# A change to a kernel

A Trainium2 kernel in raw Bass. Each change is traced through the code before it is run; then its result is given, and at the end why.

## The inputs

From the reference program:

~~~python
kernel_name = 'mk_gnn_ffn_d2_gnn_r8_ddf2d8'
~~~

The reference program's inputs, by name, type and shape:

~~~text
x: float32 [1250, 512]
src: int32 [21250]
dst: int32 [21250]
L0_gnn_Wl0: float32 [512, 512]
L0_gnn_bl0: float32 [512]
L0_gnn_Wr0: float32 [512, 512]
L0_gnn_Wl1: float32 [512, 512]
L0_gnn_bl1: float32 [512]
L0_gnn_Wr1: float32 [512, 512]
L0_ffn_w_q: float32 [512, 512]
L0_ffn_keys: float32 [8, 256, 2, 32]
L0_ffn_weight_down_embed: float32 [8192, 512]
L0_ffn_weight_up_embed: float32 [8192, 512]
L1_gnn_W1: float32 [512, 512]
L1_gnn_b1: float32 [512]
L1_gnn_W2: float32 [512, 512]
L1_gnn_b2: float32 [512]
L1_ffn_r_w1: float32 [512, 128]
L1_ffn_r_b1: float32 [128]
L1_ffn_r_w2: float32 [128, 3]
L1_ffn_r_b2: float32 [3]
L1_ffn_wq0: float32 [512, 512]
L1_ffn_wk0: float32 [512, 512]
L1_ffn_wv0: float32 [512, 512]
L1_ffn_wo0: float32 [512, 512]
L1_ffn_wq1: float32 [512, 512]
L1_ffn_wk1: float32 [512, 256]
L1_ffn_wv1: float32 [512, 256]
L1_ffn_wo1: float32 [512, 512]
L1_ffn_wq2: float32 [512, 512]
L1_ffn_wk2: float32 [512, 64]
L1_ffn_wv2: float32 [512, 64]
L1_ffn_wo2: float32 [512, 512]
~~~

## The kernel

This version passes the check below. Parts that the changes do not touch are left out, as marked.

~~~python
from contextlib import ExitStack
import concourse.bass as bass
from concourse import mybir
FP32 = mybir.dt.float32
BF16 = mybir.dt.bfloat16
FP16 = mybir.dt.float16
I32 = mybir.dt.int32
U32 = mybir.dt.uint32
ALU = mybir.AluOpType
ACT = mybir.ActivationFunctionType
X = mybir.AxisListType.X
NODES, D = 1250, 512
ROWS = 125
TILES = NODES // ROWS
FC = D // 128
EDGES = 21250
EROWS = 125
PER = 5
GROUPS = EDGES // (EROWS * PER)
WIN = 46
SLOTS = TILES + 1
WINDOWS = -(-NODES // WIN)
ADJ_W = NODES + WIN
OH_W = NODES + 3
HEADS, DKEY, KEYS, TOPK = 8, 32, 256, 16
GRID = TOPK * TOPK
DHEAD = 64
LN_EPS = 1e-5
BN_SCALE = float(1.0 / (1.0 + 1e-5) ** 0.5)
REPLACED = -3.0e38
TAKEN = -1.0e38
FREE = 1
GELU_A, GELU_C = 0.044715, 0.7978845608028654
KV_OPTS = (8, 4, 1)
SC = [(0, 512), (512, 1024), (1024, NODES)]
TB = [(0, 4), (4, 8), (8, TILES)]
def build(nc, a, out):
    ctx = ExitStack()
    with ctx:
        def sb(name, shape, dt=FP32):
            return ctx.enter_context(nc.sbuf_tensor(name, shape, dt))
        def sem(name):
            return ctx.enter_context(nc.semaphore(name))
        ds = bass.ds
# ... lines 45 to 47 left out
        xs = sb("xs", [128, TILES, D])
        wA = sb("wA", [128, FC, D])
        wB = sb("wB", [128, FC, D])
        wC = sb("wC", [128, FC, D])
        wD = sb("wD", [128, FC, D])
        wdT = sb("wdT", [128, FC, GRID])
        wu = sb("wu", [128, 2, D])
        sim = sb("sim", [128, HEADS, KEYS])
        grid = sb("grid", [128, HEADS, GRID])
        left = sb("left", [128, HEADS, GRID])
        row = sb("row", [128, D])
        colA = sb("colA", [128, FC, ROWS])
        colB = sb("colB", [128, FC, ROWS])
# ... lines 61 to 93 left out
        nmax = sb("nmax", [128, HEADS])
        psum_p = sb("psum_p", [128, HEADS])
        rinv = sb("rinv", [128, HEADS])
        ps = ctx.enter_context(nc.psum_tensor("ps", [128, 8, 512], FP32))
        xsf = xs[:, :, :].rearrange("p t n -> p (t n)")
        EG = EROWS * PER
# ... lines 100 to 119 left out
        def words(t):
            return t[:, :, :].rearrange("p a b -> p (a b)")
# ... lines 122 to 126 left out
        adjf = adj[:, :, :].rearrange("p a b -> p (a b)")
        vals = adjf[:, 0:TILES * D].rearrange("p (t n) -> p t n", n=D)
        probs = [adjf[0:ROWS, 5120 + 1250 * i:6370 + 1250 * i] for i in range(2)]
        probT = [adjf[0:ROWS, 7620 + 1250 * i:8870 + 1250 * i].rearrange("p (t n) -> p t n", n=ROWS) for i in range(2)]
        attn = adjf[0:ROWS, 10120:10632]
        outs = adjf[0:ROWS, 10632:11144]
        regAf = regA[:, :, :].rearrange("p t n -> p (t n)")
        keyT = regAf[:, 0:FC * NODES].rearrange("p (c n) -> p c n", n=NODES)
        x4T = regBf[:, 0:FC * NODES].rearrange("p (c n) -> p c n", n=NODES)
        rw1 = wdT[:, :, 0:128]
        def cols(bank):
            return ps[:, bank, 0:FC * ROWS].rearrange("p (c n) -> p c n", n=ROWS)
        psAgg, psTr, psQ = cols(0), cols(1), cols(3)
        psOut = ps[0:ROWS, 2, :]
# ... lines 141 to 146 left out
        def psS(i, c):
            return ps[0:ROWS, 3 * i + c, 0:SC[c][1] - SC[c][0]]
        def psSall(i):
            return ps[0:ROWS, 3 * i:3 * i + 3, :].rearrange("p a b -> p (a b)")[:, 0:NODES]
        psPT = ps[0:ROWS, 6, :]
        psPV = ps[0:ROWS, 7, :]
# ... lines 153 to 224 left out
        n_aggT = sem("n_aggT")
# ... lines 226 to 228 left out
        x3_done = sem("x3_done")
# ... lines 230 to 232 left out
        x4_tr = sem("x4_tr")
        x4_trT = sem("x4_trT")
# ... lines 235 to 242 left out
        kv_arrived = sem("kv_arrived")
        kv_ready = sem("kv_ready")
        qo_arrived = sem("qo_arrived")
        qo_ready = sem("qo_ready")
        k_cols = sem("k_cols")
        k_k = sem("k_k")
        k_kS = sem("k_kS")
        k_v = sem("k_v")
        k_vS = sem("k_vS")
        a_cols = sem("a_cols")
        a_q = sem("a_q")
        a_qT = sem("a_qT")
        a_s = sem("a_s")
        a_max = sem("a_max")
        a_exp = sem("a_exp")
        a_pt = sem("a_pt")
        a_ptS = sem("a_ptS")
        a_ptS2 = sem("a_ptS2")
        a_pv = sem("a_pv")
        a_dve = sem("a_dve")
        a_norm = sem("a_norm")
        a_otr = sem("a_otr")
        a_oT = sem("a_oT")
        a_o = sem("a_o")
        a_out = sem("a_out")
        stored = sem("stored")
        out_free = sem("out_free")
        FREED = (
# ... lines 271 to 273 left out
            n_aggT, x3_done, x4_tr, x4_trT, k_kS, k_v, k_vS, a_pt, a_ptS, a_ptS2,
            a_exp, a_o, a_out, out_free)
        block = ctx.enter_context(nc.Block())
        def w_view(ap):
            return ap.rearrange("(f p) n -> p f n", p=128)
        @block.sync
        def _(sp):
            sp.dma_start(src_i, a["src"].rearrange("(g e) -> g e", e=EG)).then_inc(edges_in, 16)
            sp.dma_start(dst_i, a["dst"].rearrange("(g e) -> g e", e=EG)).then_inc(edges_in, 16)
            sp.dma_start(regA[0:ROWS, :, :], a["x"].rearrange("(t p) n -> p t n", p=ROWS)).then_inc(x_in, 16)
            for freed in FREED:
                sp.sem_inc(freed, FREE)
            sp.dma_start(wA[:, :, :], w_view(a["Wl0T"])).then_inc(sage0_in, 16)
            sp.dma_start(wB[:, :, :], w_view(a["Wr0T"])).then_inc(sage0_in, 16)
            for i, n in enumerate(("bl0", "bl1", "b2")):
                sp.dma_start(biases[32 * i:32 * i + 1, :], a[n].rearrange("(o n) -> o n", o=1)).then_inc(bias_in, 16)
            sp.dma_start(wC[:, :, :], w_view(a["Wl1T"])).then_inc(sage1_in, 16)
            sp.dma_start(wD[:, :, :], w_view(a["Wr1T"])).then_inc(sage1_in, 16)
            sp.dma_start(wdT[:, :, :], w_view(a["wdT"][:, 0:GRID])).then_inc(expert_in, 16)
            sp.dma_start(wu[:, :, :], a["wu"][0:GRID, :].rearrange("(e p) n -> p e n", p=128)).then_inc(expert_in, 16)
            sp.dma_start(b1c[:, :], a["b1c"]).then_inc(b1_in, 16)
            sp.dma_start(rb1[:, :], a["rb1"].rearrange("(p o) -> p o", o=1)).then_inc(b1_in, 16)
            sp.dma_start(rw2[:, :], a["rw2"]).then_inc(b1_in, 16)
            sp.dma_start(rb2[:, :], a["rb2"].rearrange("(o n) -> o n", o=1)).then_inc(b1_in, 16)
            sp.wait_ge(s0_dense, TILES + FREE)
            sp.dma_start(wA[:, :, :], w_view(a["wq"])).then_inc(peer_in, 16)
            sp.wait_ge(keys_zero, 1)
            for h in range(HEADS):
                b = h % 4
                sp.dma_start(keyb[32 * b:32 * b + 32, h // 4, KEYS * b:KEYS * b + KEYS],
                             a["keysT"][0, h]).then_inc(peer_in, 16)
            with sp.Fori(0, TILES) as t:
                sp.wait_ge(x1_norm, t + FREE)
                sp.dma_start(xres[0:ROWS, :], a["x"].rearrange("(t p) n -> p t n", p=ROWS)[:, ds(t, 1), :]
                             ).then_inc(x_again, 16)
            sp.wait_ge(s1_dense, TILES + FREE)
            sp.dma_start(wC[:, :, :], w_view(a["W1"])).then_inc(gin_in, 16)
            sp.dma_start(wD[:, :, :], w_view(a["W2"])).then_inc(gin_in, 16)
            sp.wait_ge(f_hid, TILES + FREE)
            sp.dma_start(rw1, w_view(a["rw1"])).then_inc(router_in, 16)
            sp.wait_ge(r_sel, 1)
            sel = sp.value_load(seli[0:1, 0:1], min_val=0, max_val=2)
            for i, n_kv in enumerate(KV_OPTS):
                reps = HEADS // n_kv
                with sp.If(sel == i):
                    for w, n in ((wA, "wk"), (wB, "wv")):
                        for f in range(FC):
                            for r in range(reps):
                                dst = w[:, f, :].rearrange("p (k r d) -> p k r d", r=reps, d=DHEAD)[:, :, r, :]
                                sp.dma_start(dst, w_view(a[f"{n}{i}"])[:, f, :].rearrange("p (k d) -> p k d", d=DHEAD)
                                             ).then_inc(kv_arrived, 16)
                    sp.wait_ge(n_dense, TILES)
                    sp.dma_start(wC[:, :, :], w_view(a[f"wq{i}"])).then_inc(qo_arrived, 16)
                    sp.dma_start(wD[:, :, :], w_view(a[f"wo{i}"])).then_inc(qo_arrived, 16)
                    sp.wait_ge(kv_arrived, 16 * 2 * reps * FC)
            sp.sem_inc(kv_ready, 1)
            sp.wait_ge(qo_arrived, 32)
            sp.sem_inc(qo_ready, 1)
            with sp.Fori(0, TILES) as t:
                sp.wait_ge(a_out, t + 1 + FREE)
                sp.dma_start(out.rearrange("(t p) n -> p t n", p=ROWS)[:, ds(t, 1), :], outs).then_inc(stored, 16)
                sp.wait_ge(stored, 16 * t + 16)
                sp.sem_inc(out_free, 1)
            sp.wait_ge(stored, 16 * TILES)
        @block.gpsimd
        def _(g):
            nc.gpsimd.memset(ident[:, :], 0.0).then_inc(consts_set, 1)
            nc.gpsimd.memset(nhalf[:, :], -0.5).then_inc(consts_set, 1)
            nc.gpsimd.memset(ones_b[:, :], 1.0).then_inc(consts_set, 1)
            nc.gpsimd.memset(ones_r[:, :], 1.0).then_inc(consts_set, 1)
            g.wait_ge(consts_set, 4)
            nc.gpsimd.affine_select(out=ident[:, :], in_=ident[:, :], compare_op=ALU.not_equal, fill=1.0, base=0,
# ... lines 346 to 348 left out
            nc.gpsimd.iota(iota_w, pattern=[[1, WIN]], base=0, channel_multiplier=0,
                           allow_small_or_imprecise_dtypes=True).then_inc(iotas_set, 1)
            nc.gpsimd.memset(adjf, 0.0).then_inc(adj_zero, 1)
            def inv_std(n, dve_sem, dve_at, sem_out, b):
                g.wait_ge(dve_sem, dve_at)
                g.nop(nofuse=True)
                nc.gpsimd.tensor_scalar(rstd[0:ROWS, b:b + 1], mv[0:ROWS, b, 1:2], LN_EPS, None, ALU.add
                                        ).then_inc(sem_out, 1)
                g.wait_ge(sem_out, n + 1)
                nc.gpsimd.tensor_tensor(rstd[0:ROWS, b:b + 1], rstd[0:ROWS, b:b + 1], nhalf[0:ROWS, 0:1], ALU.pow
                                        ).then_inc(sem_out, 1)
# ... lines 360 to 413 left out
            def coefficients(t):
                g.wait_ge(b_pS, t + 1 + FREE)
                g.wait_ge(g_done, t + 1 + FREE)
                nc.gpsimd.tensor_tensor(coef[:, :], coef[:, :], gelu[:, :], ALU.mult).then_inc(b_coef, 1)
            def residual2(t):
                g.wait_ge(b_upS, t + 1 + FREE)
                nc.gpsimd.tensor_tensor(xs[0:ROWS, ds(t, 1), :], xs[0:ROWS, ds(t, 1), :], ups[0:ROWS, :].unsqueeze(1),
                                        ALU.add).then_inc(x2_done, 1)
# ... lines 422 to 452 left out
            with g.Fori(0, TILES) as t:
                g.wait_ge(x4_trT, TILES + FREE)
                g.wait_ge(k_v, t + FREE)
                g.nop(nofuse=True)
                nc.gpsimd.tensor_copy(colB[:, :, :], x4T[:, :, ds(t * ROWS, ROWS)]).then_inc(k_cols, 1)
            g.wait_ge(k_v, TILES + FREE)
            with g.Fori(0, TILES) as t:
                g.wait_ge(a_o, t + FREE)
                g.nop(nofuse=True)
                nc.gpsimd.tensor_copy(colB[:, :, :], x4T[:, :, ds(t * ROWS, ROWS)]).then_inc(a_cols, 1)
        @block.scalar
        def _(act):
            with act.Fori(0, TILES) as t:
                act.wait_ge(s0_tr, t + 1 + FREE)
                act.wait_ge(s0_dense, t + FREE)
                nc.scalar.copy(colB[:, :, :], psTr).then_inc(s0_trT, 1)
                act.wait_ge(s0_dense, t + 1 + FREE)
                nc.scalar.activation(regB[0:ROWS, ds(t, 1), :], psOut.unsqueeze(1), ACT.Relu).then_inc(s0_out, 1)
            def rows_T(t):
                act.wait_ge(s1_tr, t + 1)
                act.wait_ge(f_q, t + FREE)
                nc.scalar.copy(colB[:, :, :], psTr).then_inc(s1_trT, 1)
            def front(t):
                act.wait_ge(f_tr, t + 1 + FREE)
# ... lines 477 to 528 left out
            def x4_T(t):
                act.wait_ge(x4_tr, t + 1 + FREE)
                nc.scalar.copy(x4T[:, :, ds(t * ROWS, ROWS)], psTr).then_inc(x4_trT, 1)
# ... lines 532 to 544 left out
            act.wait_ge(r_hid, 1)
            nc.scalar.activation(hidr[:, :], psE[:, 0:1], ACT.Relu, bias=rb1[:, 0:1]).then_inc(r_hidS, 1)
            act.wait_ge(r_dve, 2)
            nc.scalar.activation(rt[0:1, 8:11], rt[0:1, 0:3], ACT.Exp, bias=rt[0:1, 4:5],
                                 accum_out=rt[0:1, 12:13]).then_inc(r_exp, 1)
            with act.Fori(0, TILES) as t:
                act.wait_ge(k_k, t + 1)
                nc.scalar.copy(keyT[:, :, ds(t * ROWS, ROWS)], psQ).then_inc(k_kS, 1)
            with act.Fori(0, TILES) as t:
                act.wait_ge(a_q, t + 1)
                nc.scalar.mul(colA[:, :, :], cols(6), DHEAD ** -0.5).then_inc(a_qT, 1)
                for h in range(HEADS):
                    if h >= 1:
                        act.wait_ge(a_pt, 3 * HEADS * t + 3 * h + FREE)
                        nc.scalar.copy(probT[(h - 1) % 2][:, 8:10, :],
                                       psPT[:, 0:2 * ROWS].rearrange("p (t n) -> p t n", n=ROWS)).then_inc(a_ptS2, 1)
                    act.wait_ge(a_max, HEADS * t + h + 1)
                    nc.scalar.activation(probs[h % 2], psSall(h % 2), ACT.Exp, bias=nmax[0:ROWS, h:h + 1],
                                         accum_out=psum_p[0:ROWS, h:h + 1]).then_inc(a_exp, 1)
                act.wait_ge(a_pt, 3 * HEADS * (t + 1) + FREE)
                nc.scalar.copy(probT[(HEADS - 1) % 2][:, 8:10, :],
                               psPT[:, 0:2 * ROWS].rearrange("p (t n) -> p t n", n=ROWS)).then_inc(a_ptS2, 1)
                act.wait_ge(a_otr, t + 1)
                nc.scalar.copy(colB[:, :, :], cols(6)).then_inc(a_oT, 1)
        @block.vector
        def _(v):
# ... lines 571 to 575 left out
            v.wait_ge(edge_dve, 3)
            nc.vector.tensor_scalar(rel_f, dst_f, bm[:, 0:1], None, ALU.subtract).then_inc(edge_dve, 1)
            v.wait_ge(edge_dve, 4)
            nc.vector.tensor_reduce(bm[:, 1:2], rel_f, X, ALU.max).then_inc(edge_dve, 1)
            v.wait_ge(edge_cols, 1)
            nc.vector.tensor_copy(src_c.rearrange("p g j -> p j g"),
# ... lines 582 to 674 left out
            def mean_T2(t):
                v.wait_ge(f_hid, t + FREE)
                mean_T(t, s1_agg, s1_dense, s1_aggT)
# ... lines 678 to 799 left out
            v.wait_ge(r_dve, 1)
            nc.vector.tensor_reduce(rt[0:1, 4:5], rt[0:1, 0:3], X, ALU.max, negate=True).then_inc(r_dve, 1)
            v.wait_ge(r_exp, 1)
            nc.vector.reciprocal(rt[0:1, 13:14], rt[0:1, 12:13]).then_inc(r_dve, 1)
            v.wait_ge(r_dve, 3)
            nc.vector.tensor_scalar(rt[0:1, 16:19], rt[0:1, 8:11], rt[0:1, 13:14], None, ALU.mult).then_inc(r_dve, 1)
            v.wait_ge(r_dve, 4)
            nc.vector.tensor_reduce(rt[0:1, 20:21], rt[0:1, 16:19], X, ALU.max).then_inc(r_dve, 1)
            v.wait_ge(r_dve, 5)
            nc.vector.tensor_scalar(rt[0:1, 24:27], rt[0:1, 16:19], rt[0:1, 20:21], None, ALU.is_lt).then_inc(r_dve, 1)
            v.wait_ge(r_dve, 6)
            nc.vector.tensor_scalar(rt[0:1, 28:29], rt[0:1, 25:26], 1.0, None, ALU.add).then_inc(r_dve, 1)
            v.wait_ge(r_dve, 7)
            nc.vector.tensor_tensor(seli[0:1, 0:1], rt[0:1, 28:29], rt[0:1, 24:25], ALU.mult).then_inc(r_sel, 1)
            with v.Fori(0, TILES) as t:
                v.wait_ge(k_v, t + 1 + FREE)
                nc.vector.tensor_copy(vals[0:ROWS, ds(t, 1), :], psOut.unsqueeze(1)).then_inc(k_vS, 1)
            def probs_T(t, h, c):
                lo, hi = TB[c]
                v.wait_ge(a_pt, 3 * HEADS * t + 3 * h + c + 1 + FREE)
                nc.vector.tensor_copy(probT[h % 2][:, lo:hi, :],
                                      psPT[:, 0:(hi - lo) * ROWS].rearrange("p (t n) -> p t n", n=ROWS)
                                      ).then_inc(a_ptS, 1)
            with v.Fori(0, TILES) as t:
                for h in range(HEADS):
                    if h >= 1:
                        probs_T(t, h - 1, 0)
                        probs_T(t, h - 1, 1)
                    v.wait_ge(a_s, HEADS * t + h + 1)
                    v.wait_ge(a_exp, HEADS * t + FREE)
                    nc.vector.tensor_reduce(nmax[0:ROWS, h:h + 1], psSall(h % 2), X, ALU.max, negate=True
                                            ).then_inc(a_max, 1)
                probs_T(t, HEADS - 1, 0)
                probs_T(t, HEADS - 1, 1)
                v.wait_ge(a_exp, HEADS * t + HEADS + FREE)
                nc.vector.reciprocal(rinv[0:ROWS, :], psum_p[0:ROWS, :]).then_inc(a_dve, 1)
                v.wait_ge(a_dve, t + 1)
                v.wait_ge(a_pv, HEADS * (t + 1))
                nc.vector.tensor_tensor(attn.rearrange("p (h d) -> p h d", d=DHEAD), psPV.rearrange("p (h d) -> p h d", d=DHEAD),
                                        rinv[0:ROWS, :].unsqueeze(2).broadcast_to([ROWS, HEADS, DHEAD]),
                                        ALU.mult).then_inc(a_norm, 1)
                v.wait_ge(a_o, t + 1 + FREE)
                v.wait_ge(out_free, t + FREE)
                nc.vector.tensor_tensor(outs.unsqueeze(1), ps[0:ROWS, 7, :].unsqueeze(1), xs[0:ROWS, ds(t, 1), :], ALU.add
                                        ).then_inc(a_out, 1)
        @block.tensor
        def _(pe):
# ... lines 847 to 855 left out
            tr(psE[0:1, 2 * PER * GROUPS:(2 * PER + 1) * GROUPS], bm[:, 0:1], idg)
            tr(psE[0:1, (2 * PER + 1) * GROUPS:(2 * PER + 2) * GROUPS], bm[:, 1:2], idg).then_inc(edge_cols, 1)
            def count(b, ohs):
                for t in range(TILES):
# ... lines 860 to 885 left out
            def transpose4(o, x):
                for f in range(FC):
                    last = tr(o[:, f, :], x[:, 128 * f:128 * f + 128], idr)
                return last
            def to_rows(o, lhs, w, start=True, stop=True):
                for f in range(FC):
                    last = mm(o, lhs[:, f, :], w[:, f, :], start=start and f == 0, stop=stop and f == FC - 1)
                return last
            def to_cols(o, w, rhs):
                for c in range(o.shape[1]):
                    for f in range(FC):
                        last = mm(o[:, c, :], w[:, f, 128 * c:128 * c + 128], rhs[:, f, :],
                                  start=f == 0, stop=f == FC - 1)
                return last
            def bias(o, i, stop):
                return mm(o, ones_r[32 * i:32 * i + 1, :], biases[32 * i:32 * i + 1, :], start=False, stop=stop)
# ... lines 902 to 970 left out
            def gin(t):
                pe.wait_ge(n_aggT, t + FREE)
                aggregate(t, regA).then_inc(n_agg, 1)
# ... lines 974 to 1000 left out
            pe.wait_ge(r_hidS, 1)
            mm(psE[0:1, 4:7], hidr[:, :], rw2[:, :], start=True, stop=True).then_inc(r_logit, 1)
            pe.wait_ge(kv_ready, 1)
            with pe.Fori(0, TILES) as t:
                pe.wait_ge(k_cols, t + 1)
                pe.wait_ge(k_kS, t + FREE)
                to_cols(psQ, wA, colB).then_inc(k_k, 1)
                pe.wait_ge(k_vS, t + FREE)
                to_rows(psOut, colB, wB).then_inc(k_v, 1)
            pe.wait_ge(qo_ready, 1)
            pe.wait_ge(k_kS, TILES + FREE)
            pe.wait_ge(k_vS, TILES + FREE)
            def score(t, h, c):
                r = slice(64 * (h % 2), 64 * (h % 2) + 64)
                if c == 0 and h >= 2:
                    pe.wait_ge(a_exp, HEADS * t + h - 1 + FREE)
                last = mm(psS(h % 2, c), colA[r, h // 2, :], keyT[r, h // 2, SC[c][0]:SC[c][1]], start=True, stop=True)
                if c == 2:
                    last.then_inc(a_s, 1)
            def prob_tr(t, h, c):
                lo, hi = TB[c]
                pe.wait_ge(a_exp, HEADS * t + h + 1 + FREE)
                if c == 0:
                    pe.wait_ge(a_ptS2, HEADS * t + h + FREE)
                else:
                    pe.wait_ge(a_ptS, 2 * HEADS * t + 2 * h + c + FREE)
                for k in range(lo, hi):
                    last = tr(psPT[:, ROWS * (k - lo):ROWS * (k - lo + 1)], probs[h % 2][:, ROWS * k:ROWS * (k + 1)], idr)
                last.then_inc(a_pt, 1)
            def prob_v(t, h):
                pe.wait_ge(a_ptS, 2 * HEADS * t + 2 * h + 2 + FREE)
                pe.wait_ge(a_ptS2, HEADS * t + h + 1 + FREE)
                for k in range(TILES):
                    last = mm(psPV[:, DHEAD * h:DHEAD * (h + 1)], probT[h % 2][:, k, :],
                              vals[0:ROWS, k, DHEAD * h:DHEAD * (h + 1)], start=k == 0, stop=k == TILES - 1)
                last.then_inc(a_pv, 1)
            with pe.Fori(0, TILES) as t:
                pe.wait_ge(a_cols, t + 1)
                pe.wait_ge(a_out, t + FREE)
                to_cols(cols(6), wC, colB).then_inc(a_q, 1)
                pe.wait_ge(a_qT, t + 1)
                for c in range(3):
                    score(t, 0, c)
                for h in range(HEADS):
                    for c in range(3):
                        if h + 1 < HEADS:
                            score(t, h + 1, c)
                        prob_tr(t, h, c)
                    if h >= 1:
                        prob_v(t, h - 1)
                prob_v(t, HEADS - 1)
                pe.wait_ge(a_norm, t + 1)
                transpose4(cols(6), attn).then_inc(a_otr, 1)
                pe.wait_ge(a_oT, t + 1)
                to_rows(ps[0:ROWS, 7, :], colB, wD).then_inc(a_o, 1)
def kernel(x, src, dst, L0_gnn_Wl0, L0_gnn_bl0, L0_gnn_Wr0, L0_gnn_Wl1, L0_gnn_bl1, L0_gnn_Wr1, L0_ffn_w_q,
# ... lines 1057 to 1073 left out
    for name, value in given.items():
        v = np.ascontiguousarray(value)
        arrays[f"in_{name}"] = v
        aps[name] = nc.dram_tensor(f"in_{name}", v.shape, mybir.dt.from_np(v.dtype), kind="ExternalInput").ap()
    out = nc.dram_tensor("out_x", (NODES, D), FP32, kind="ExternalOutput").ap()
# ... lines 1079 to 1082 left out
~~~

## The check

Each version is built for the chip and then run in the instruction-level simulator with its race detector on. The run must end, and the outputs must be finite and agree with the reference within bounds. A version can fail by a data race, a semaphore race, a deadlock, NaN or inf, wrong values, a read of memory that it has not written, or a refusal by the build. The simulator fills memory that was never written with NaN and refuses most reads of bytes that still belong to an earlier tile.

## Change 1, to the kernel above

~~~diff
--- before.py
+++ after.py
@@ -32,7 +32,7 @@
 FREE = 1
 GELU_A, GELU_C = 0.044715, 0.7978845608028654
 KV_OPTS = (8, 4, 1)
-SC = [(0, 512), (512, 1024), (1024, NODES)]
+SC = [[(0, 512), (512, 1024), (1024, NODES)], [(0, 286), (286, 798), (798, NODES)]]
 TB = [(0, 4), (4, 8), (8, TILES)]
 def build(nc, a, out):
     ctx = ExitStack()
@@ -52,9 +52,10 @@
         wD = sb("wD", [128, FC, D])
         wdT = sb("wdT", [128, FC, GRID])
         wu = sb("wu", [128, 2, D])
-        sim = sb("sim", [128, HEADS, KEYS])
-        grid = sb("grid", [128, HEADS, GRID])
-        left = sb("left", [128, HEADS, GRID])
+        work = sb("work", [128, 3, HEADS, KEYS])
+        sim = work[:, 0, :, :]
+        grid = work[:, 1, :, :]
+        left = work[:, 2, :, :]
         row = sb("row", [128, D])
         colA = sb("colA", [128, FC, ROWS])
         colB = sb("colB", [128, FC, ROWS])
@@ -118,20 +119,25 @@
             "p (b j w) -> p b j w", b=2, j=PER)
         iota_n = regBf[0:EROWS, 3500:3500 + 640].bitcast(FP16)[:, 0:OH_W]
         def words(t):
-            return t[:, :, :].rearrange("p a b -> p (a b)")
+            return t.rearrange("p a b -> p (a b)")
         oh_src = [[oh_src0[:, j, :] for j in range(PER)],
                   [words((sim, sim, grid, grid, left)[j])[0:EROWS, 640 * (j % 2):640 * (j % 2) + 640].bitcast(BF16)[:, 0:OH_W]
                    for j in range(PER)]]
         rdeg = adj[:, TILES, 0:NODES]
         keyb = wB[:, :, :].rearrange("p a b -> p (a b)").rearrange("p (c n) -> p c n", c=2)
         adjf = adj[:, :, :].rearrange("p a b -> p (a b)")
-        vals = adjf[:, 0:TILES * D].rearrange("p (t n) -> p t n", n=D)
-        probs = [adjf[0:ROWS, 5120 + 1250 * i:6370 + 1250 * i] for i in range(2)]
-        probT = [adjf[0:ROWS, 7620 + 1250 * i:8870 + 1250 * i].rearrange("p (t n) -> p t n", n=ROWS) for i in range(2)]
-        attn = adjf[0:ROWS, 10120:10632]
-        outs = adjf[0:ROWS, 10632:11144]
+        key_h = adjf[:, 0:5000].bitcast(FP16).rearrange("p (h n) -> p h n", n=NODES)
+        key_l = adjf[:, 5000:10000].bitcast(FP16).rearrange("p (h n) -> p h n", n=NODES)
+        probs = [adjf[0:ROWS, 10000 + 1250 * i:11250 + 1250 * i] for i in range(2)]
+        cross = adjf[:, 10000:12500].bitcast(FP16).rearrange("p (c n) -> p c n", n=NODES)
+        attn = adjf[0:ROWS, 12500:13012]
+        outs = adjf[0:ROWS, 13012:13524]
+        vals = work[:, :, :, :].rearrange("p a b c -> p (a b c)")[0:ROWS, 0:TILES * D].bitcast(FP16).rearrange(
+            "p (t s n) -> p t s n", s=2, n=D)
+        probT = [w[0:ROWS, :, :].rearrange("p a b -> p (a b)")[:, 0:1250].bitcast(FP16).rearrange(
+            "p (s t n) -> p s t n", s=2, n=ROWS) for w in (wA, wB)]
         regAf = regA[:, :, :].rearrange("p t n -> p (t n)")
-        keyT = regAf[:, 0:FC * NODES].rearrange("p (c n) -> p c n", n=NODES)
+        query = regAf[:, 0:5000].bitcast(FP16).rearrange("p (h n) -> p h n", n=NODES)
         x4T = regBf[:, 0:FC * NODES].rearrange("p (c n) -> p c n", n=NODES)
         rw1 = wdT[:, :, 0:128]
         def cols(bank):
@@ -144,11 +150,10 @@
         psUp = ps[0:ROWS, 7, :]
         psAdj = [ps[:, i, 0:SLOTS * WIN].rearrange("p (s w) -> p s w", w=WIN) for i in range(2)]
         psE = ps[:, 2, :]
-        def psS(i, c):
-            return ps[0:ROWS, 3 * i + c, 0:SC[c][1] - SC[c][0]]
-        def psSall(i):
-            return ps[0:ROWS, 3 * i:3 * i + 3, :].rearrange("p a b -> p (a b)")[:, 0:NODES]
-        psPT = ps[0:ROWS, 6, :]
+        psf = ps[0:ROWS, :, :].rearrange("p a b -> p (a b)")
+        def psScore(i):
+            return psf[:, NODES * i:NODES * (i + 1)]
+        psTP = [ps[0:ROWS, 5 + i, :] for i in range(2)]
         psPV = ps[0:ROWS, 7, :]
         x_in = sem("x_in")
         edges_in = sem("edges_in")
@@ -246,34 +251,64 @@
         qo_ready = sem("qo_ready")
         k_cols = sem("k_cols")
         k_k = sem("k_k")
-        k_kS = sem("k_kS")
+        k_high = sem("k_high")
+        k_low = sem("k_low")
+        k_q = sem("k_q")
+        q_high = sem("q_high")
+        q_low = sem("q_low")
         k_v = sem("k_v")
-        k_vS = sem("k_vS")
-        a_cols = sem("a_cols")
-        a_q = sem("a_q")
-        a_qT = sem("a_qT")
-        a_s = sem("a_s")
+        v_high = sem("v_high")
+        v_low = sem("v_low")
+        crossed = sem("crossed")
+        a_score = sem("a_score")
         a_max = sem("a_max")
         a_exp = sem("a_exp")
-        a_pt = sem("a_pt")
-        a_ptS = sem("a_ptS")
-        a_ptS2 = sem("a_ptS2")
+        a_tr = sem("a_tr")
+        tr_act = sem("tr_act")
+        tr_dve = sem("tr_dve")
         a_pv = sem("a_pv")
-        a_dve = sem("a_dve")
+        a_inv = sem("a_inv")
         a_norm = sem("a_norm")
-        a_otr = sem("a_otr")
-        a_oT = sem("a_oT")
-        a_o = sem("a_o")
-        a_out = sem("a_out")
         stored = sem("stored")
         out_free = sem("out_free")
         FREED = (
             adj_added, s0_aggT, s0_tr, s0_trT, s0_dense, s0_out, s1_aggT, s1_dense,
             x1_norm, f_tr, f_trT, f_q, f_qT, f_simS, f_hid, f_hidT, p_top, p_grid,
             p_exp, p_weight, p_diag, b_p, b_pS, b_up, b_upS, g_done, x2_done,
-            n_aggT, x3_done, x4_tr, x4_trT, k_kS, k_v, k_vS, a_pt, a_ptS, a_ptS2,
-            a_exp, a_o, a_out, out_free)
+            n_aggT, x3_done, x4_tr, x4_trT, k_high, k_low, q_high, q_low, k_v, v_high, v_low,
+            tr_dve, out_free)
         block = ctx.enter_context(nc.Block())
+        def turns(t, h):
+            out_ = ["probs"] * 3 if (h >= 2 or not first(t)) and (not last_(t) or h < 2) else []
+            if not first(t) and h == 3:
+                out_ = out_ + ["attnT"]
+            if not first(t) and h == 4:
+                out_ = out_ + ["out"]
+            return out_
+        def first(t):
+            return isinstance(t, int) and t == 0
+        def last_(t):
+            return isinstance(t, int) and t == TILES
+        def turn(t, h, n):
+            kinds = [k for h_ in range(HEADS) for k in turns(1, h_)]
+            if first(t):
+                at, base = sum(len(turns(0, h_)) for h_ in range(h)) + n, 0
+                kinds = ["probs"] * (3 * HEADS - 6)
+                act = dve = max(at - 1, 0)
+                return at, at, act, dve
+            at = sum(len(turns(1, h_)) for h_ in range(h)) + n
+            if last_(t):
+                at = sum(len(turns(TILES, h_)) for h_ in range(h)) + n
+                kinds = [k for h_ in range(HEADS) for k in turns(TILES, h_)]
+            seq = ["probs", "probs"] + kinds
+            act = sum(k != "out" for k in seq[:at + 1]) - 2
+            dve = sum(k != "attnT" for k in seq[:at + 1]) - 2
+            n0, a0 = 3 * HEADS - 6, 3 * HEADS - 6
+            return at, n0 + (t - 1) * (3 * HEADS + 2) + at, a0 + (t - 1) * (3 * HEADS + 1) + act, \
+                a0 + (t - 1) * (3 * HEADS + 1) + dve
+        def OUT_DVE(t):
+            seq = [k for h_ in range(5) for k in turns(1, h_)]
+            return 3 * HEADS - 6 + t * (3 * HEADS + 1) + sum(k != "attnT" for k in seq)
         def w_view(ap):
             return ap.rearrange("(f p) n -> p f n", p=128)
         @block.sync
@@ -318,19 +353,33 @@
                 with sp.If(sel == i):
                     for w, n in ((wA, "wk"), (wB, "wv")):
                         for f in range(FC):
-                            for r in range(reps):
-                                dst = w[:, f, :].rearrange("p (k r d) -> p k r d", r=reps, d=DHEAD)[:, :, r, :]
-                                sp.dma_start(dst, w_view(a[f"{n}{i}"])[:, f, :].rearrange("p (k d) -> p k d", d=DHEAD)
-                                             ).then_inc(kv_arrived, 16)
+                            dst = w[:, f, :].rearrange("p (k r d) -> p k r d", r=reps, d=DHEAD)
+                            rows_ = w_view(a[f"{n}{i}"])[:, f, :].rearrange("p (k d) -> p k d", d=DHEAD)
+                            sp.dma_start(dst, rows_.unsqueeze(2).broadcast_to([128, n_kv, reps, DHEAD])
+                                         ).then_inc(kv_arrived, 16)
                     sp.wait_ge(n_dense, TILES)
                     sp.dma_start(wC[:, :, :], w_view(a[f"wq{i}"])).then_inc(qo_arrived, 16)
                     sp.dma_start(wD[:, :, :], w_view(a[f"wo{i}"])).then_inc(qo_arrived, 16)
-                    sp.wait_ge(kv_arrived, 16 * 2 * reps * FC)
+            sp.wait_ge(kv_arrived, 16 * 2 * FC)
             sp.sem_inc(kv_ready, 1)
             sp.wait_ge(qo_arrived, 32)
             sp.sem_inc(qo_ready, 1)
+            for part in range(2):
+                n = TILES // 2 * (part + 1)
+                at = slice(NODES // 2 * part, NODES // 2 * (part + 1))
+                sp.wait_ge(k_high, n + FREE)
+                sp.wait_ge(k_low, n + FREE)
+                for k in (key_h, key_l):
+                    kk = k.rearrange("p (c e) n -> p e c n", e=2)
+                    sp.dma_start(kk[64:128, 0, :, at], kk[0:64, 0, :, at]).then_inc(crossed, 16)
+                    sp.dma_start(kk[0:64, 1, :, at], kk[64:128, 1, :, at]).then_inc(crossed, 16)
+                sp.wait_ge(q_high, n + FREE)
+                sp.wait_ge(q_low, n + FREE)
+                qq = query.rearrange("p (c e) n -> p e c n", e=2)
+                sp.dma_start(qq[64:128, 0, :, at], cross[0:64, :, at]).then_inc(crossed, 16)
+                sp.dma_start(qq[0:64, 1, :, at], cross[64:128, :, at]).then_inc(crossed, 16)
             with sp.Fori(0, TILES) as t:
-                sp.wait_ge(a_out, t + 1 + FREE)
+                sp.wait_ge(tr_dve, OUT_DVE(t) + FREE)
                 sp.dma_start(out.rearrange("(t p) n -> p t n", p=ROWS)[:, ds(t, 1), :], outs).then_inc(stored, 16)
                 sp.wait_ge(stored, 16 * t + 16)
                 sp.sem_inc(out_free, 1)
@@ -450,16 +499,11 @@
                     inv_std(4 * u + 2 * b, ln3_dve, 4 * u + 2 * (b + 1), ln3_rstd, b)
             with g.Fori(0, TILES) as t:
                 inv_std(2 * t, x4_dve, 2 * t + 2, x4_rstd, 0)
+            g.wait_ge(x4_trT, TILES + FREE)
             with g.Fori(0, TILES) as t:
-                g.wait_ge(x4_trT, TILES + FREE)
                 g.wait_ge(k_v, t + FREE)
                 g.nop(nofuse=True)
                 nc.gpsimd.tensor_copy(colB[:, :, :], x4T[:, :, ds(t * ROWS, ROWS)]).then_inc(k_cols, 1)
-            g.wait_ge(k_v, TILES + FREE)
-            with g.Fori(0, TILES) as t:
-                g.wait_ge(a_o, t + FREE)
-                g.nop(nofuse=True)
-                nc.gpsimd.tensor_copy(colB[:, :, :], x4T[:, :, ds(t * ROWS, ROWS)]).then_inc(a_cols, 1)
         @block.scalar
         def _(act):
             with act.Fori(0, TILES) as t:
@@ -547,25 +591,59 @@
             act.wait_ge(r_dve, 2)
             nc.scalar.activation(rt[0:1, 8:11], rt[0:1, 0:3], ACT.Exp, bias=rt[0:1, 4:5],
                                  accum_out=rt[0:1, 12:13]).then_inc(r_exp, 1)
+            kk = key_h.rearrange("p (c e) n -> p e c n", e=2)
+            qq = query.rearrange("p (c e) n -> p e c n", e=2)
             with act.Fori(0, TILES) as t:
+                at = ds(t * ROWS, ROWS)
                 act.wait_ge(k_k, t + 1)
-                nc.scalar.copy(keyT[:, :, ds(t * ROWS, ROWS)], psQ).then_inc(k_kS, 1)
-            with act.Fori(0, TILES) as t:
-                act.wait_ge(a_q, t + 1)
-                nc.scalar.mul(colA[:, :, :], cols(6), DHEAD ** -0.5).then_inc(a_qT, 1)
+                nc.scalar.copy(kk[0:64, 0, :, at], psQ[0:64, :, :])
+                nc.scalar.copy(kk[64:128, 1, :, at], psQ[64:128, :, :]).then_inc(k_high, 1)
+                act.wait_ge(k_q, t + 1)
+                nc.scalar.mul(qq[0:64, 0, :, at], psTr[0:64, :, :], DHEAD ** -0.5)
+                nc.scalar.mul(cross[64:128, :, at], psTr[64:128, :, :], DHEAD ** -0.5).then_inc(q_high, 1)
+                act.wait_ge(k_v, t + 1 + FREE)
+                nc.scalar.copy(vals[:, ds(t, 1), 0, :], psOut.unsqueeze(1)).then_inc(v_high, 1)
+            def exp_head(t, h):
+                n = HEADS * t + h
+                act.wait_ge(a_max, n + 1)
+                if h == 0 and not first(t):
+                    act.wait_ge(a_inv, t)
+                nc.scalar.activation(probs[h % 2], psScore(h % 2), ACT.Exp, bias=nmax[0:ROWS, h:h + 1],
+                                     accum_out=psum_p[0:ROWS, h:h + 1]).then_inc(a_exp, 1)
+            def act_turn(t, h, n, kind):
+                _, number, *_ = turn(t, h, n)
+                if kind == "out":
+                    return
+                act.wait_ge(a_tr, number + 1)
+                bank = turn(t, h, n)[0] % 2
+                if kind == "attnT":
+                    nc.scalar.copy(colB[:, :, :], cols(5 + bank)).then_inc(tr_act, 1)
+                    return
+                lo, hi = TB[n]
+                if n == 0:
+                    i = HEADS * t + h - 2
+                    if not (first(t) and h < 4):
+                        act.wait_ge(a_pv, i - 1)
+                nc.scalar.copy(probT[h % 2][:, 0, lo:hi, :],
+                               psTP[bank][:, 0:(hi - lo) * ROWS].rearrange("p (t n) -> p t n", n=ROWS)
+                               ).then_inc(tr_act, 1)
+            def act_step(t, h):
+                kinds = turns(t, h)
+                if kinds:
+                    act_turn(t, h, 0, kinds[0])
+                if not first(t) and h == 0:
+                    exp_head(t - 1, HEADS - 1)
+                elif h >= 1 and not last_(t):
+                    exp_head(t, h - 1)
+                for n in range(1, len(kinds)):
+                    act_turn(t, h, n, kinds[n])
+            for h in range(HEADS):
+                act_step(0, h)
+            with act.Fori(1, TILES) as t:
                 for h in range(HEADS):
-                    if h >= 1:
-                        act.wait_ge(a_pt, 3 * HEADS * t + 3 * h + FREE)
-                        nc.scalar.copy(probT[(h - 1) % 2][:, 8:10, :],
-                                       psPT[:, 0:2 * ROWS].rearrange("p (t n) -> p t n", n=ROWS)).then_inc(a_ptS2, 1)
-                    act.wait_ge(a_max, HEADS * t + h + 1)
-                    nc.scalar.activation(probs[h % 2], psSall(h % 2), ACT.Exp, bias=nmax[0:ROWS, h:h + 1],
-                                         accum_out=psum_p[0:ROWS, h:h + 1]).then_inc(a_exp, 1)
-                act.wait_ge(a_pt, 3 * HEADS * (t + 1) + FREE)
-                nc.scalar.copy(probT[(HEADS - 1) % 2][:, 8:10, :],
-                               psPT[:, 0:2 * ROWS].rearrange("p (t n) -> p t n", n=ROWS)).then_inc(a_ptS2, 1)
-                act.wait_ge(a_otr, t + 1)
-                nc.scalar.copy(colB[:, :, :], cols(6)).then_inc(a_oT, 1)
+                    act_step(t, h)
+            for h in range(HEADS):
+                act_step(TILES, h)
         @block.vector
         def _(v):
             v.wait_ge(edges_in, 32)
@@ -811,37 +889,76 @@
             nc.vector.tensor_scalar(rt[0:1, 28:29], rt[0:1, 25:26], 1.0, None, ALU.add).then_inc(r_dve, 1)
             v.wait_ge(r_dve, 7)
             nc.vector.tensor_tensor(seli[0:1, 0:1], rt[0:1, 28:29], rt[0:1, 24:25], ALU.mult).then_inc(r_sel, 1)
+            kl = key_l.rearrange("p (c e) n -> p e c n", e=2)
+            kk = key_h.rearrange("p (c e) n -> p e c n", e=2)
+            qq = query.rearrange("p (c e) n -> p e c n", e=2)
             with v.Fori(0, TILES) as t:
-                v.wait_ge(k_v, t + 1 + FREE)
-                nc.vector.tensor_copy(vals[0:ROWS, ds(t, 1), :], psOut.unsqueeze(1)).then_inc(k_vS, 1)
-            def probs_T(t, h, c):
-                lo, hi = TB[c]
-                v.wait_ge(a_pt, 3 * HEADS * t + 3 * h + c + 1 + FREE)
-                nc.vector.tensor_copy(probT[h % 2][:, lo:hi, :],
-                                      psPT[:, 0:(hi - lo) * ROWS].rearrange("p (t n) -> p t n", n=ROWS)
-                                      ).then_inc(a_ptS, 1)
-            with v.Fori(0, TILES) as t:
+                at = ds(t * ROWS, ROWS)
+                v.wait_ge(k_high, t + 1 + FREE)
+                nc.vector.tensor_tensor(kl[0:64, 0, :, at], psQ[0:64, :, :], kk[0:64, 0, :, at], ALU.subtract)
+                nc.vector.tensor_tensor(kl[64:128, 1, :, at], psQ[64:128, :, :], kk[64:128, 1, :, at], ALU.subtract
+                                        ).then_inc(k_low, 1)
+                v.wait_ge(q_high, t + 1 + FREE)
+                nc.vector.scalar_tensor_tensor(cross[0:64, :, at], psTr[0:64, :, :], DHEAD ** -0.5,
+                                               qq[0:64, 0, :, at], ALU.mult, ALU.subtract)
+                nc.vector.scalar_tensor_tensor(qq[64:128, 1, :, at], psTr[64:128, :, :], DHEAD ** -0.5,
+                                               cross[64:128, :, at], ALU.mult, ALU.subtract).then_inc(q_low, 1)
+                v.wait_ge(v_high, t + 1 + FREE)
+                nc.vector.tensor_tensor(vals[:, ds(t, 1), 1, :], psOut.unsqueeze(1), vals[:, ds(t, 1), 0, :],
+                                        ALU.subtract).then_inc(v_low, 1)
+            def max_head(t, h):
+                n = HEADS * t + h
+                v.wait_ge(a_score, n + 1)
+                if not first(t):
+                    v.wait_ge(a_exp, HEADS * (t - 1) + h + 1)
+                nc.vector.tensor_reduce(nmax[0:ROWS, h:h + 1], psScore(h % 2), X, ALU.max, negate=True
+                                        ).then_inc(a_max, 1)
+            def dve_turn(t, h, n, kind):
+                place, number, act_n, _ = turn(t, h, n)
+                bank = place % 2
+                if kind == "attnT":
+                    return
+                if kind == "out":
+                    v.wait_ge(a_tr, number + 1)
+                    v.wait_ge(out_free, t - 1 + FREE)
+                    nc.vector.tensor_tensor(outs.unsqueeze(1), psTP[bank].unsqueeze(1), xs[0:ROWS, ds(t - 1, 1), :],
+                                            ALU.add).then_inc(tr_dve, 1)
+                    return
+                lo, hi = TB[n]
+                v.wait_ge(tr_act, taken_act(t, h, n) + 1)
+                nc.vector.tensor_tensor(probT[h % 2][:, 1, lo:hi, :],
+                                        psTP[bank][:, 0:(hi - lo) * ROWS].rearrange("p (t n) -> p t n", n=ROWS),
+                                        probT[h % 2][:, 0, lo:hi, :], ALU.subtract).then_inc(tr_dve, 1)
+            def taken_act(t, h, n):
+                if first(t):
+                    return turn(t, h, n)[0]
+                k = [x for h_ in range(h) for x in turns(t if last_(t) else 1, h_)] + turns(t if last_(t) else 1, h)[:n]
+                return 3 * HEADS - 6 + (t - 1) * (3 * HEADS + 1) + sum(x != "out" for x in k)
+            def dve_step(t, h):
+                kinds = turns(t, h)
+                if not first(t) and h == 0:
+                    max_head(t - 1, HEADS - 1)
+                elif h >= 1 and not last_(t):
+                    max_head(t, h - 1)
+                for n, kind in enumerate(kinds):
+                    dve_turn(t, h, n, kind)
+                if not first(t) and h == 0:
+                    v.wait_ge(a_exp, HEADS * t)
+                    nc.vector.reciprocal(rinv[0:ROWS, :], psum_p[0:ROWS, :]).then_inc(a_inv, 1)
+                if not first(t) and h == 2:
+                    v.wait_ge(a_inv, t)
+                    v.wait_ge(a_pv, HEADS * t)
+                    nc.vector.tensor_tensor(attn.rearrange("p (h d) -> p h d", d=DHEAD),
+                                            psPV.rearrange("p (h d) -> p h d", d=DHEAD),
+                                            rinv[0:ROWS, :].unsqueeze(2).broadcast_to([ROWS, HEADS, DHEAD]),
+                                            ALU.mult).then_inc(a_norm, 1)
+            for h in range(HEADS):
+                dve_step(0, h)
+            with v.Fori(1, TILES) as t:
                 for h in range(HEADS):
-                    if h >= 1:
-                        probs_T(t, h - 1, 0)
-                        probs_T(t, h - 1, 1)
-                    v.wait_ge(a_s, HEADS * t + h + 1)
-                    v.wait_ge(a_exp, HEADS * t + FREE)
-                    nc.vector.tensor_reduce(nmax[0:ROWS, h:h + 1], psSall(h % 2), X, ALU.max, negate=True
-                                            ).then_inc(a_max, 1)
-                probs_T(t, HEADS - 1, 0)
-                probs_T(t, HEADS - 1, 1)
-                v.wait_ge(a_exp, HEADS * t + HEADS + FREE)
-                nc.vector.reciprocal(rinv[0:ROWS, :], psum_p[0:ROWS, :]).then_inc(a_dve, 1)
-                v.wait_ge(a_dve, t + 1)
-                v.wait_ge(a_pv, HEADS * (t + 1))
-                nc.vector.tensor_tensor(attn.rearrange("p (h d) -> p h d", d=DHEAD), psPV.rearrange("p (h d) -> p h d", d=DHEAD),
-                                        rinv[0:ROWS, :].unsqueeze(2).broadcast_to([ROWS, HEADS, DHEAD]),
-                                        ALU.mult).then_inc(a_norm, 1)
-                v.wait_ge(a_o, t + 1 + FREE)
-                v.wait_ge(out_free, t + FREE)
-                nc.vector.tensor_tensor(outs.unsqueeze(1), ps[0:ROWS, 7, :].unsqueeze(1), xs[0:ROWS, ds(t, 1), :], ALU.add
-                                        ).then_inc(a_out, 1)
+                    dve_step(t, h)
+            for h in range(HEADS):
+                dve_step(TILES, h)
         @block.tensor
         def _(pe):
             mm, tr = nc.tensor.matmul, nc.tensor.transpose
@@ -1001,58 +1118,87 @@
             pe.wait_ge(r_hidS, 1)
             mm(psE[0:1, 4:7], hidr[:, :], rw2[:, :], start=True, stop=True).then_inc(r_logit, 1)
             pe.wait_ge(kv_ready, 1)
+            pe.wait_ge(qo_ready, 1)
             with pe.Fori(0, TILES) as t:
+                xt = x4T[:, :, ds(t * ROWS, ROWS)]
+                pe.wait_ge(k_low, t + FREE)
+                to_cols(psQ, wA, xt).then_inc(k_k, 1)
+                pe.wait_ge(q_low, t + FREE)
+                to_cols(psTr, wC, xt).then_inc(k_q, 1)
                 pe.wait_ge(k_cols, t + 1)
-                pe.wait_ge(k_kS, t + FREE)
-                to_cols(psQ, wA, colB).then_inc(k_k, 1)
-                pe.wait_ge(k_vS, t + FREE)
+                pe.wait_ge(v_low, t + FREE)
                 to_rows(psOut, colB, wB).then_inc(k_v, 1)
-            pe.wait_ge(qo_ready, 1)
-            pe.wait_ge(k_kS, TILES + FREE)
-            pe.wait_ge(k_vS, TILES + FREE)
+            pe.wait_ge(crossed, 16 * 12)
+            pe.wait_ge(v_low, TILES + FREE)
             def score(t, h, c):
-                r = slice(64 * (h % 2), 64 * (h % 2) + 64)
-                if c == 0 and h >= 2:
-                    pe.wait_ge(a_exp, HEADS * t + h - 1 + FREE)
-                last = mm(psS(h % 2, c), colA[r, h // 2, :], keyT[r, h // 2, SC[c][0]:SC[c][1]], start=True, stop=True)
+                if c == 0 and not (first(t) and h < 2):
+                    pe.wait_ge(a_exp, HEADS * t + h - 1)
+                lo, hi = SC[h % 2][c]
+                o = psScore(h % 2)[:, lo:hi]
+                q = query[:, h, ds(t * ROWS, ROWS)]
+                mm(o, q, key_h[:, h, lo:hi], start=True, stop=False)
+                last = mm(o, q, key_l[:, h, lo:hi], start=False, stop=True)
                 if c == 2:
-                    last.then_inc(a_s, 1)
-            def prob_tr(t, h, c):
-                lo, hi = TB[c]
-                pe.wait_ge(a_exp, HEADS * t + h + 1 + FREE)
-                if c == 0:
-                    pe.wait_ge(a_ptS2, HEADS * t + h + FREE)
+                    last.then_inc(a_score, 1)
+            def pe_turn(t, h, n, kind):
+                place, number, act_n, dve_n = turn(t, h, n)
+                bank = place % 2
+                if not (first(t) and place < 2):
+                    pe.wait_ge(tr_act, act_n)
+                    pe.wait_ge(tr_dve, dve_n + FREE)
+                if kind == "attnT":
+                    pe.wait_ge(a_norm, t)
+                    transpose4(cols(5 + bank), attn).then_inc(a_tr, 1)
+                elif kind == "out":
+                    pe.wait_ge(tr_act, attn_taken(t))
+                    to_rows(psTP[bank], colB, wD).then_inc(a_tr, 1)
                 else:
-                    pe.wait_ge(a_ptS, 2 * HEADS * t + 2 * h + c + FREE)
-                for k in range(lo, hi):
-                    last = tr(psPT[:, ROWS * (k - lo):ROWS * (k - lo + 1)], probs[h % 2][:, ROWS * k:ROWS * (k + 1)], idr)
-                last.then_inc(a_pt, 1)
-            def prob_v(t, h):
-                pe.wait_ge(a_ptS, 2 * HEADS * t + 2 * h + 2 + FREE)
-                pe.wait_ge(a_ptS2, HEADS * t + h + 1 + FREE)
+                    lo, hi = TB[n]
+                    if n == 0:
+                        pe.wait_ge(a_exp, HEADS * t + h - 1)
+                    for k in range(lo, hi):
+                        last = tr(psTP[bank][:, ROWS * (k - lo):ROWS * (k - lo + 1)],
+                                  probs[h % 2][:, ROWS * k:ROWS * (k + 1)], idr)
+                    last.then_inc(a_tr, 1)
+            def attn_taken(t):
+                k = [x for h_ in range(4) for x in turns(t if last_(t) else 1, h_)]
+                return 3 * HEADS - 6 + (t - 1) * (3 * HEADS + 1) + sum(x != "out" for x in k)
+            def taken_by_dve(t, h):
+                if first(t):
+                    return sum(len(turns(0, h_)) for h_ in range(h + 1))
+                k = [x for h_ in range(h + 1) for x in turns(t if last_(t) else 1, h_)]
+                return 3 * HEADS - 6 + (t - 1) * (3 * HEADS + 1) + sum(x != "attnT" for x in k)
+            def prob_v(t, h, step_t, step_h):
+                pe.wait_ge(tr_dve, (taken_by_dve(step_t, step_h - 1) if step_h else taken_before(step_t)) + FREE)
+                if h == 0 and not first(t):
+                    pe.wait_ge(a_norm, t)
                 for k in range(TILES):
-                    last = mm(psPV[:, DHEAD * h:DHEAD * (h + 1)], probT[h % 2][:, k, :],
-                              vals[0:ROWS, k, DHEAD * h:DHEAD * (h + 1)], start=k == 0, stop=k == TILES - 1)
+                    for i in range(2):
+                        for j in range(2):
+                            last = mm(psPV[:, DHEAD * h:DHEAD * (h + 1)], probT[h % 2][:, i, k, :],
+                                      vals[:, k, j, DHEAD * h:DHEAD * (h + 1)],
+                                      start=k == i == j == 0, stop=k == TILES - 1 and i == j == 1)
                 last.then_inc(a_pv, 1)
-            with pe.Fori(0, TILES) as t:
-                pe.wait_ge(a_cols, t + 1)
-                pe.wait_ge(a_out, t + FREE)
-                to_cols(cols(6), wC, colB).then_inc(a_q, 1)
-                pe.wait_ge(a_qT, t + 1)
-                for c in range(3):
-                    score(t, 0, c)
+            def taken_before(t):
+                return 3 * HEADS - 6 + (t - 1) * (3 * HEADS + 1)
+            def pe_step(t, h):
+                kinds = turns(t, h)
+                for c in range(max(3, len(kinds))):
+                    if c < 3 and not last_(t):
+                        score(t, h, c)
+                    if c < len(kinds):
+                        pe_turn(t, h, c, kinds[c])
+                if h < 3 and not first(t):
+                    prob_v(t - 1, h + 5, t, h)
+                elif h >= 3 and not last_(t):
+                    prob_v(t, h - 3, t, h)
+            for h in range(HEADS):
+                pe_step(0, h)
+            with pe.Fori(1, TILES) as t:
                 for h in range(HEADS):
-                    for c in range(3):
-                        if h + 1 < HEADS:
-                            score(t, h + 1, c)
-                        prob_tr(t, h, c)
-                    if h >= 1:
-                        prob_v(t, h - 1)
-                prob_v(t, HEADS - 1)
-                pe.wait_ge(a_norm, t + 1)
-                transpose4(cols(6), attn).then_inc(a_otr, 1)
-                pe.wait_ge(a_oT, t + 1)
-                to_rows(ps[0:ROWS, 7, :], colB, wD).then_inc(a_o, 1)
+                    pe_step(t, h)
+            for h in range(HEADS):
+                pe_step(TILES, h)
 def kernel(x, src, dst, L0_gnn_Wl0, L0_gnn_bl0, L0_gnn_Wr0, L0_gnn_Wl1, L0_gnn_bl1, L0_gnn_Wr1, L0_ffn_w_q,
            L0_ffn_keys, L0_ffn_weight_down_embed, L0_ffn_weight_up_embed, L1_gnn_W1, L1_gnn_b1, L1_gnn_W2,
            L1_gnn_b2, L1_ffn_r_w1, L1_ffn_r_b1, L1_ffn_r_w2, L1_ffn_r_b2, L1_ffn_wq0, L1_ffn_wk0, L1_ffn_wv0,
~~~

### Trace

1. Hunks in order.
 - `SC` becomes two splits.
 - `sim`, `grid`, `left` become views of `work`.
 - `words` takes an AP.
 - `key_h`, `key_l`, `probs`, `cross`, `attn`, `outs` share `adjf`; `vals` moves to `work`; `probT` to `wA`/`wB`; `query` to `regA`.
 - `psScore` packs two score rows over banks 0 to 4; `psTP` is banks 5 and 6.
 - New semaphores and the `FREED` list; `turns`, `turn`, `OUT_DVE` compute counts in Python.
 - SP: broadcast K/V loads, one `kv_arrived` wait, twelve `crossed` DMAs, and a store wait on `tr_dve`.
 - GpSimd: the second column loop goes.
 - ACT, DVE, PE: a K/Q/V phase with high and low FP16 parts, then a pipeline of TILES + 1 steps.

2. Sizes. `work` has 3*8*256 = 6144 words, the same as the three tensors. `vals` takes 5120 words, which are 10240 FP16 = 10*2*512. `key_h` takes 5000 words = 8*1250 FP16. `outs` ends at word 13524; `adj` is indexed at slot `TILES` and its declared shape is left out, but 11 slots of `ADJ_W` 1296 would give 14256. `probT` takes 1250 of 2048 words. These fit.

3. K/V load: `wait_ge(kv_arrived, 16 * 2 * FC)` is 128; each option issues 2*4 DMAs, 8*16 = 128. Agreement. For `n_kv` = 4 the source has dims 128, 4, 2, 64 with a zero step. The Trainium skill allows a repeated source and gives no dim-count limit, so a builder refusal here remains an open, unproven possibility.

4. Does PE read `x4T` too early? `to_cols(psQ, wA, xt)` precedes the wait on `k_cols`. Assuming ACT calls `x4_T` in the left-out lines before `act.wait_ge(r_hid, 1)`, its `x4T` copies precede the `hidr` activation, and PE waits `r_hidS`. The Trainium skill's TensorE page calls ScalarE a strict FIFO. The call site is hidden; the printed lines show no fault.

5. K phase, t = 0: PE writes `psQ`; ACT copies two halves, `k_high`; DVE subtracts, `k_low`. At t = 1 PE waits `k_low` at 2, so bank 3 is free. `q_low` and `v_low` do the same for banks 1 and 2. Halves: even heads get high in partitions 0:64 and low crossed into 64:128; odd heads get low in 64:128 and high crossed into 0:64. `key_h` and `key_l` are duplicated in both halves, so the product is complete. Each DVE op has one PSUM and one SBUF tensor input, which is legal. `crossed`: 6 DMAs per part, 12*16 = 192, and PE waits `16 * 12`. `cross` and `probs` alias, but the first exp follows a score, which follows this wait.

6. Step counts. `turns(0, h)`: three probs for h = 2..7, 18 turns. `turns(t, h)` for t = 1..9: 24 probs, `attnT` at h = 3, `out` at h = 4, 26 turns. `turns(TILES, h)`: 3 + 3 probs for h < 2, then `attnT` and `out`, 8 turns. DVE increments `tr_dve` for all but `attnT`: 18, then 25 per middle step, then 7. ACT likewise skips only `out`. 18 and 26 are even, so bank parity holds across steps.

7. Bank reuse: in `turn`, at = 0 of t = 1 gives act = 18 + 1 - 2 = 17, the turn two back. At t = 0, place 2 gives 1. These are right. `probs` overwrite: exp of head n follows ACT's turns for head n-2, each of which waited on `a_tr`. `probT` overwrite: `a_pv` at i - 1 covers head i - 2, the previous user of that slot. `prob_v` waits `taken_by_dve` of the preceding step. `psPV` is rewritten only after `a_norm`. No fault.

8. Bank 2 holds the tail of `psScore(0)` (words 1024 to 1249) and the head of `psScore(1)` (1250 to 1535). `score(0, 1, 0)` has no wait, while DVE's max of head 0 may read bank 2. Elements are disjoint, but nothing orders PE's write against that read. The Trainium skill's PSUM page names this a bank × quadrant collision, even on disjoint columns. Whether the detector counts disjoint columns is not shown by the printed lines. This stays a possible B.

9. Store wait: `sp.wait_ge(tr_dve, OUT_DVE(t) + FREE)`. `OUT_DVE(t)` = 18 + 25t + the non-`attnT` turns of a middle step through h = 4, namely 15 probs + 1 `out` = 16.
 - t = 0: 18 + 16 + 1 = 35. DVE's `out` in step 1 is its 16th increment there, so the counter with `FREE` is 35. Right.
 - t = 4: 18 + 100 + 17 = 135; step 5's `out` reaches 18 + 100 + 16 + 1 = 135. Right.
 - t = 9: 18 + 225 + 17 = 260. The tile is produced in step 10 = TILES, which has only 6 probs before `out`.

10. Is 260 ever reached? All increments: `sem_inc(freed, FREE)` gives 1; `dve_step(0, h)` gives 18; nine loop trips give 225; `dve_step(TILES, h)` gives 7. The total is 251. The `Fori` on SP runs `TILES` trips, so its tenth trip waits for 260 against a final 251. No other printed line increments `tr_dve`, which is a new name, so left-out unchanged lines cannot name it. SP then never issues the last store, and the end `wait_ge(stored, 16 * TILES)` is not reached.

11. Does the final DVE step itself complete? Its `out` waits `out_free` at `t - 1 + FREE` = 10; SP has stored nine tiles, 9 + 1 = 10. It completes, and SP hangs. The helper `taken_act` does branch on `last_(t)`, while `OUT_DVE` does not.

12. Weighing: the shortfall of 9 in step 10 is certain on every schedule. The shared bank 2 of step 8 would be met earlier if the detector flags disjoint columns, and the broadcast DMA could be refused; both are only possible. The forecast is a hang on SP's last store.

Verdict before the run: it deadlocks (chance of passing: 3 in 100).

### Result

The version failed with a data race.

~~~text
PsumBankConflict: PSUM bank conflict (core 0): DVE READ(ps) and the earlier PE WRITE(ps) both use PSUM bank 2, partitions 0-31, and nothing orders them: the earlier instruction is PE instruction #4465 and engine DVE is only synchronized with PE instructions through #4463.
Prior Instruction I-3243 :  PE Matmult out=[dt.float32@ps_set+1250:[[4096, 125], [1, 286]]] in=[dt.float16@adj_set+11250:[[28512, 128], [1, 286]], dt.float16@regA_set+1250:[[10240, 128], [1, 125]]] start_tensor_calc=False stop_tensor_calc=True tile_size=(128, 128) tile_position=(0, 0) 
Current Instruction I-1972 : DVE TensorReduce wait:S[a_score]>=1 out=[dt.float32@nmax_set:[[8, 125], [1, 1]]] in=[dt.float32@ps_set:[[4096, 125], [1, 1250]]] op=AluOpType.max axis=AxisListType.X negate=True  update:S[a_max]++1
~~~

## Trying a fix

Step 8: the write at `ps_set+1250`, 286 columns, is `score(0, 1, 0)`; the `TensorReduce` reading bank 2 is `max_head(0, 0)`. Bank 2 writes must follow `a_exp` of the previous head, as the third chunk, else ACT's first turn deadlocks. Steps 9 and 10 hold too: mend `OUT_DVE`.

~~~diff
--- before.py
+++ after.py
@@ -33,5 +33,5 @@
 GELU_A, GELU_C = 0.044715, 0.7978845608028654
 KV_OPTS = (8, 4, 1)
-SC = [[(0, 512), (512, 1024), (1024, NODES)], [(0, 286), (286, 798), (798, NODES)]]
+SC = [[(0, 512), (512, 1024), (1024, NODES)], [(286, 798), (798, NODES), (0, 286)]]
 TB = [(0, 4), (4, 8), (8, TILES)]
 def build(nc, a, out):
@@ -308,5 +308,5 @@
                 a0 + (t - 1) * (3 * HEADS + 1) + dve
         def OUT_DVE(t):
-            seq = [k for h_ in range(5) for k in turns(1, h_)]
+            seq = [k for h_ in range(5) for k in turns(t + 1 if isinstance(t, int) else 1, h_)]
             return 3 * HEADS - 6 + t * (3 * HEADS + 1) + sum(k != "attnT" for k in seq)
         def w_view(ap):
@@ -379,9 +379,12 @@
                 sp.dma_start(qq[64:128, 0, :, at], cross[0:64, :, at]).then_inc(crossed, 16)
                 sp.dma_start(qq[0:64, 1, :, at], cross[64:128, :, at]).then_inc(crossed, 16)
-            with sp.Fori(0, TILES) as t:
+            def store(t):
                 sp.wait_ge(tr_dve, OUT_DVE(t) + FREE)
                 sp.dma_start(out.rearrange("(t p) n -> p t n", p=ROWS)[:, ds(t, 1), :], outs).then_inc(stored, 16)
                 sp.wait_ge(stored, 16 * t + 16)
                 sp.sem_inc(out_free, 1)
+            with sp.Fori(0, TILES - 1) as t:
+                store(t)
+            store(TILES - 1)
             sp.wait_ge(stored, 16 * TILES)
         @block.gpsimd
@@ -1134,4 +1137,6 @@
                 if c == 0 and not (first(t) and h < 2):
                     pe.wait_ge(a_exp, HEADS * t + h - 1)
+                if c == 2 and not (first(t) and h == 0):
+                    pe.wait_ge(a_exp, HEADS * t + h)
                 lo, hi = SC[h % 2][c]
                 o = psScore(h % 2)[:, lo:hi]
~~~

Both heads now write bank 2 as chunk 2, after the previous head's exp, which itself follows that head's max. PE issues turns 0 and 1 before this wait, so ACT can take turn 0 and reach the exp; no cycle appears. The last store waits 18 + 225 + 7 + 1 = 251, the final count. A later race in the rewritten pipeline, unseen so far, remains the main risk. Chance of passing: 80 in 100.

The patched version passed the check.

The run confirms the bank 2 repair together with the store repair; it tested neither alone, and the patched version was not run on a chip. The patch cures the race. It gives up the overlap of a head's bank 2 piece with the previous head's exp.

"as the third chunk, else ACT's first turn deadlocks" is too narrow: a wait before the second piece also follows PE's turn 0, so only the first position deadlocks.

## Why change 1 failed

The deciding rule, from the Trainium skill's PSUM page, is ordering by bank and quadrant, not by address. The skill measured disjoint columns colliding, so a chip would be harmed whenever the accesses overlap in time.

The kernel before the change used whole banks in `psS`, `3 * i + c`, so two consecutive heads shared none.

The trace in hindsight. Step 8 found the pair but left it "a possible B", saying that "Whether the detector counts disjoint columns is not shown". The Trainium skill's rule, cited in that step, already covers disjoint columns, and the check fails any data race. With no wait, the accesses are unordered on every schedule.

Step 12 therefore ranked it wrongly: the conflict lies in the first score steps, the hang at the last store. Step 8 also looked only at head 1 of t = 0, though the wait `HEADS * t + h - 1` covers the exps only through head h - 2 and so leaves every next head open. Step 7's "No fault" covered the turns' banks and `psPV`, not the bank shared by the score rows.

The arithmetic of steps 9 and 10 recounts correctly, but no run showed that hang. The patched version does not have it: the last store stands outside the loop, and `OUT_DVE(TILES - 1)` uses the shorter last step, so the wait is 251.

To carry over. When PSUM rows are packed so that two of them share a bank, check that any two engines' accesses to that bank in the same 32-partition quadrant are ordered one way or the other, disjoint columns included. An unordered pair there is a certain finding, to be ranked by how early it is met.
